# Attention phase, Vector stream: two-half inverse norms interleaved with other work, rank dealing and one normalisation moved, a wider normed-output buffer

A Trainium2 kernel in raw Bass, reviewed for correctness before it was run.

## The reference

~~~python
import numpy as np
import jax
import jax.numpy as jnp
def _softmax(x, axis=-1):
    return jax.nn.softmax(x, axis=axis)
def _gelu(x):
    return jax.nn.gelu(x, approximate=True)
def _silu(x):
    return jax.nn.silu(x)
def _sigmoid(x):
    return jax.nn.sigmoid(x)
def _layernorm(x, axis=-1, eps=1e-05):
    m = jnp.mean(x, axis=axis, keepdims=True)
    v = jnp.var(x, axis=axis, keepdims=True)
    return (x - m) / jnp.sqrt(v + eps)
def _scatter_add(tgt, idx, src, axis=0):
    return tgt.at[idx].add(src)
def _segment_sum(src, seg, n):
    return jax.ops.segment_sum(src, seg, n)
kernel_name = 'mk_recurrent_d1_jaxref_r8_b737e2'
def setup_inputs(seed: int=0):
    np.random.seed(seed)
    _w = jnp.asarray
    def _L0_attn_setup():
        import jax, jax.numpy as jnp
        import numpy as np
        import math
        EMB = 256
        HEADS = 16
        HEAD_DIM = EMB // HEADS
        SCALE = math.sqrt(HEAD_DIM)
        def srms_norm(x, eps_min=1e-12):
            d = x.shape[-1]
            xf = x.astype(jnp.float32)
            norm = jnp.linalg.norm(xf * (1.0 / math.sqrt(d)), axis=-1, keepdims=True)
            norm = jnp.maximum(norm, eps_min)
            return (xf / norm).astype(x.dtype)
        key = jax.random.key(seed)
        ks = jax.random.split(key, 6)
        x = jax.random.normal(ks[0], (4, 512, EMB), dtype=jnp.float32)
        std = 1.0 / math.sqrt(EMB)
        Wq = jax.random.normal(ks[1], (EMB, EMB), dtype=jnp.float32) * std
        Wk = jax.random.normal(ks[2], (EMB, EMB), dtype=jnp.float32) * std
        Wv = jax.random.normal(ks[3], (EMB, EMB), dtype=jnp.float32) * std
        Wu = jax.random.normal(ks[4], (EMB, EMB), dtype=jnp.float32) * std
        Wo = jax.random.normal(ks[5], (EMB, EMB), dtype=jnp.float32) * std
        return {'x': x, 'Wq': Wq, 'Wk': Wk, 'Wv': Wv, 'Wu': Wu, 'Wo': Wo}
    _L0_attn_in = _L0_attn_setup()
    def _L0_ffn_setup():
        import jax, jax.numpy as jnp
        import numpy as np
        TOP_K = 4
        def _silu_and_mul(gu):
            g, u = jnp.split(gu, 2, axis=-1)
            return jax.nn.silu(g) * u
        key = jax.random.key(seed)
        ks = jax.random.split(key, 7)
        H, E, I, Is = (256, 16, 176, 704)
        s = 0.02
        return {'hidden_states': jax.random.normal(ks[0], (4, 128, H), dtype=jnp.float32), 'gate_w': jax.random.normal(ks[1], (E, H), dtype=jnp.float32) * s, 'sgate_w': jax.random.normal(ks[2], (1, H), dtype=jnp.float32) * s, 'w13': jax.random.normal(ks[3], (E, 2 * I, H), dtype=jnp.float32) * s, 'w2': jax.random.normal(ks[4], (E, H, I), dtype=jnp.float32) * s, 'shared_gate_up_w': jax.random.normal(ks[5], (2 * Is, H), dtype=jnp.float32) * s, 'shared_down_w': jax.random.normal(ks[6], (H, Is), dtype=jnp.float32) * s}
    _L0_ffn_in = _L0_ffn_setup()
    _d = {'L0_attn_x': _L0_attn_in['x'], 'L0_attn_Wq': _L0_attn_in['Wq'], 'L0_attn_Wk': _L0_attn_in['Wk'], 'L0_attn_Wv': _L0_attn_in['Wv'], 'L0_attn_Wu': _L0_attn_in['Wu'], 'L0_attn_Wo': _L0_attn_in['Wo'], 'L0_ffn_gate_w': _L0_ffn_in['gate_w'], 'L0_ffn_sgate_w': _L0_ffn_in['sgate_w'], 'L0_ffn_w13': _L0_ffn_in['w13'], 'L0_ffn_w2': _L0_ffn_in['w2'], 'L0_ffn_shared_gate_up_w': _L0_ffn_in['shared_gate_up_w'], 'L0_ffn_shared_down_w': _L0_ffn_in['shared_down_w']}
    _x0 = _d['L0_attn_x']
    _d['L0_attn_x'] = jax.random.normal(jax.random.fold_in(jax.random.key(seed), 1), (4, 1024, 256), dtype=_x0.dtype)
    del _x0
    return _d
def reference(L0_attn_x, L0_attn_Wq, L0_attn_Wk, L0_attn_Wv, L0_attn_Wu, L0_attn_Wo, L0_ffn_gate_w, L0_ffn_sgate_w, L0_ffn_w13, L0_ffn_w2, L0_ffn_shared_gate_up_w, L0_ffn_shared_down_w):
    def _L0_attn_ref(x, Wq, Wk, Wv, Wu, Wo):
        import jax, jax.numpy as jnp
        import numpy as np
        import math
        EMB = 256
        HEADS = 16
        HEAD_DIM = EMB // HEADS
        SCALE = math.sqrt(HEAD_DIM)
        def srms_norm(x, eps_min=1e-12):
            d = x.shape[-1]
            xf = x.astype(jnp.float32)
            norm = jnp.linalg.norm(xf * (1.0 / math.sqrt(d)), axis=-1, keepdims=True)
            norm = jnp.maximum(norm, eps_min)
            return (xf / norm).astype(x.dtype)
        B, L, D = x.shape
        H, dh = (HEADS, HEAD_DIM)
        q = (x @ Wq).reshape(B, L, H, dh).transpose(0, 2, 1, 3)
        k = (x @ Wk).reshape(B, L, H, dh).transpose(0, 2, 1, 3)
        v = (x @ Wv).reshape(B, L, H, dh).transpose(0, 2, 1, 3)
        u = (x @ Wu).reshape(B, L, H, dh).transpose(0, 2, 1, 3)
        q = jax.nn.relu(q) / SCALE
        k = jax.nn.relu(k) / SCALE
        u = jax.nn.silu(u)
        kv = jnp.einsum('bhlk,bhlv->bhkv', k, v)
        out = jnp.einsum('bhlk,bhkv->bhlv', q, kv)
        out = srms_norm(out) * u
        out = out.transpose(0, 2, 1, 3).reshape(B, L, D)
        return out @ Wo
    def _L0_ffn_ref(hidden_states, gate_w, sgate_w, w13, w2, shared_gate_up_w, shared_down_w):
        import jax, jax.numpy as jnp
        import numpy as np
        TOP_K = 4
        def _silu_and_mul(gu):
            g, u = jnp.split(gu, 2, axis=-1)
            return jax.nn.silu(g) * u
        B, S, H = hidden_states.shape
        x = hidden_states.reshape(-1, H)
        E = gate_w.shape[0]
        shared = _silu_and_mul(x @ shared_gate_up_w.T) @ shared_down_w.T
        shared = shared * jax.nn.sigmoid(x @ sgate_w.T)
        router_logits = x @ gate_w.T
        routing_weights = jax.nn.softmax(router_logits.astype(jnp.float32), axis=-1)
        topk_w, topk_ids = jax.lax.top_k(routing_weights, TOP_K)
        def body(acc, ew):
            w13_e, w2_e, e = ew
            coef = jnp.sum(jnp.where(topk_ids == e, topk_w, 0.0), axis=-1)
            h = _silu_and_mul(x @ w13_e.T)
            acc = acc + (h @ w2_e.T).astype(jnp.float32) * coef[:, None]
            return (acc, None)
        init = jnp.zeros((x.shape[0], H), dtype=jnp.float32)
        sparse_out, _ = jax.lax.scan(body, init, (w13, w2, jnp.arange(E)))
        out = shared + sparse_out.astype(x.dtype)
        return out.reshape(B, S, H)
    x = L0_attn_x
    xn = _layernorm(x, axis=-1)
    s = _L0_attn_ref(xn, L0_attn_Wq, L0_attn_Wk, L0_attn_Wv, L0_attn_Wu, L0_attn_Wo)
    g = _silu(_L0_ffn_ref(xn, L0_ffn_gate_w, L0_ffn_sgate_w, L0_ffn_w13, L0_ffn_w2, L0_ffn_shared_gate_up_w, L0_ffn_shared_down_w))
    x = x + s * g
    return x
_drawn_inputs = setup_inputs
def setup_inputs(seed=0):
    import zlib
    import numpy as np
    out = dict(_drawn_inputs(seed))
    spreads = {}
    factors = {'L0_attn_Wq': 8.0,
     'L0_attn_Wk': 8.0,
     'L0_attn_Wv': 8.0,
     'L0_attn_Wu': 8.0,
     'L0_attn_Wo': 8.0,
     'L0_ffn_gate_w': 8.0,
     'L0_ffn_sgate_w': 8.0,
     'L0_ffn_w13': 8.0,
     'L0_ffn_w2': 8.0,
     'L0_ffn_shared_gate_up_w': 8.0,
     'L0_ffn_shared_down_w': 8.0}
    for name, (base, spread) in spreads.items():
        noise = np.random.default_rng([zlib.crc32(name.encode()), seed]).standard_normal(out[name].shape)
        drawn = base * np.exp(spread * noise) if base else spread * noise
        out[name] = jnp.asarray(drawn.astype(out[name].dtype))
    for name, factor in factors.items():
        out[name] = (out[name] * factor).astype(out[name].dtype)
    return out
~~~

## The kernel before

This version passed the check below.

Parts that the change does not touch are left out, as marked.

~~~python
from contextlib import ExitStack
import concourse.bass as bass
from concourse import mybir
ALU = mybir.AluOpType
ACT = mybir.ActivationFunctionType
AX = mybir.AxisListType
F32 = mybir.dt.float32
R32 = mybir.dt.float32r
I32 = mybir.dt.int32
P = 128
HALF = P // 2
H = 256
KC = H // P
T = 256
S = T // P
HEAD = 16
E = 16
I = 176
SHARED = 4
NE = E + SHARED
IR = I - P
EPS = 1e-5
TOPK = 4
NONE = -3.0e38
MAGIC = float(0x5F3759DF)
CK, CV, CU, CG, CQ = 0, 256, 512, 768, 786
NG = CQ - CG
NPROJ = CQ + 256
NUP = 3 * P
CD = KC * NUP
NW = CD + 2 * H
NTOKENS = 4096
MAXTILE = NTOKENS * TOPK // T + E
MINTILE = NTOKENS * TOPK // T
NTILE = MAXTILE + 4
KI, KM, KL, KE, KR = 0, P, 2 * P, 3 * P, 3 * P + E
NCONST = KR + NTILE
def build(nc, x, wproj, wo, wffn, consts, out):
    NT = out.shape[0] // P
    NU = NT // S
    NB = 4
    UB = NU // NB
    TB = UB * S
    CAP = NU * T + T
    with ExitStack() as top:
        def psum(name, ctx, banks=1):
            return ctx.enter_context(nc.psum_tensor(name, [P, banks * 512], F32))
        def sem(name, ctx):
            return ctx.enter_context(nc.semaphore(name))
        def sb(name, shape, dt, ctx):
            return ctx.enter_context(nc.sbuf_tensor(name, shape, dt))
        xg = nc.dram_tensor("xg", (E * CAP, H), F32, kind="Internal").ap()
        yg = nc.dram_tensor("yg", (MAXTILE * T, H), F32, kind="Internal").ap()
        xnd = nc.dram_tensor("xnd", (NU * T, H), F32, kind="Internal").ap()
# ... lines 55 to 58 left out
        route = {
            "logit": sb("logit", [P, NT, 1 + E], F32, top),
            "slot": sb("slot", [P, NT, E], F32, top),
            "slot4": sb("slot4", [P, NT, TOPK], F32, top),
            "shift": sb("shift", [P, E], F32, top),
            "count": sb("count", [P, E], F32, top),
            "count_i": sb("count_i", [P, E], I32, top),
            "first": sb("first", [P, E + 1], I32, top),
            "tile_row": sb("tile_row", [P, NTILE], I32, top),
            "row4": sb("row4", [P, NT, TOPK], I32, top),
            "weight": sb("weight", [P, TOPK, NT], F32, top),
            "gate": sb("gate", [P, NT], F32, top),
        }
        x_v = x.rearrange("(n s p) h -> n p s h", s=S, p=P)
        out_v = out.rearrange("(n s p) h -> n p s h", s=S, p=P)
        attention(nc, sb, psum, sem, x_v, wproj, wo, consts, xnd, xg, yg, xT_hi, xT_lo, s_sb, route, ident, NT, NB, UB, TB, CAP)
        with ExitStack() as mid:
            wsh_hi = sb("wsh_hi", [P, SHARED, NW], R32, mid)
            wsh_lo = sb("wsh_lo", [P, SHARED, NW], R32, mid)
            routed_experts(nc, sb, psum, sem, wffn, consts, xg, yg, route, wsh_hi, wsh_lo, ident, NT, CAP)
            shared_and_finish(nc, sb, psum, sem, wsh_hi, wsh_lo, x_v, yg, xT_hi, xT_lo, s_sb, route, out_v, NT, NU)
def rsqrt_steps(nc, link, v, vh, i32, y, t):
    link(nc.vector.tensor_scalar(i32, v.bitcast(I32), 1, None, ALU.logical_shift_right))
    nc.vector.tensor_scalar(vh, v, -0.5, None, ALU.mult)
    link(nc.vector.tensor_scalar(y.bitcast(I32), i32, -1.0, MAGIC, ALU.mult, ALU.add))
    for _ in range(3):
        link(nc.vector.tensor_tensor(t, vh, y, ALU.mult))
        link(nc.vector.tensor_tensor(t, t, y, ALU.mult))
        link(nc.vector.scalar_tensor_tensor(out=y, in0=t, scalar=1.5, in1=y, op0=ALU.add, op1=ALU.mult))
RSQRT_LINKS = 11
def attention(nc, sb, psum, sem, x_v, wproj, wo, consts, xnd, xg, yg, xT_hi, xT_lo, s_sb, route, ident, NT, NB, UB, TB, CAP):
    DEAL = 16 * TOPK * TB
    with ExitStack() as ctx:
        mask = sb("mask", [P, P], F32, ctx)
        wp_raw = sb("wp_raw", [P, KC * NPROJ], F32, ctx)
        wp_hi = sb("wp_hi", [P, KC, NPROJ], R32, ctx)
        wp_lo = sb("wp_lo", [P, KC, NPROJ], R32, ctx)
        wo_sb = sb("wo_sb", [P, KC * H], F32, ctx)
        xin = sb("xin", [P, 2, S, H], F32, ctx)
        xn = sb("xn", [P, 2, S, H], F32, ctx)
        xs_hi = sb("xs_hi", [P, 2, KC, T], R32, ctx)
        xs_lo = sb("xs_lo", [P, 2, KC, T], R32, ctx)
        stats = sb("stats", [P, S, 6], F32, ctx)
        mv = sb("mv", [P, S, 2], F32, ctx)
        var = sb("var", [P, S], F32, ctx)
        varh = sb("varh", [P, S], F32, ctx)
        vari = sb("vari", [P, S], I32, ctx)
        rstd = sb("rstd", [P, S], F32, ctx)
        vart = sb("vart", [P, S], F32, ctx)
        k_sb = sb("k_sb", [P, S, H], F32, ctx)
        v_sb = sb("v_sb", [P, S, H], F32, ctx)
        q_sb = sb("q_sb", [P, KC, UB * T], F32, ctx)
        kvm = sb("kvm", [P, KC, P], F32, ctx)
        u_sb = sb("u_sb", [P, TB, H], F32, ctx)
        sq = sb("sq", [P, 2, H], F32, ctx)
        ms = sb("ms", [P, TB * HEAD], F32, ctx)
        msh = sb("msh", [P, TB * HEAD], F32, ctx)
        msi = sb("msi", [P, TB * HEAD], I32, ctx)
        mst = sb("mst", [P, TB * HEAD], F32, ctx)
        rn = sb("rn", [P, TB * HEAD], F32, ctx)
        at = sb("at", [P, 2, H], F32, ctx)
        aT = sb("aT", [P, 2, KC, P], F32, ctx)
        lg = sb("lg", [P, TB, 25], F32, ctx)
        top8 = sb("top8", [P, TB, 8], F32, ctx)
        rp = sb("rp", [P, TB, 24], F32, ctx)
        tri = sb("tri", [P, P], F32, ctx)
        ones = sb("ones", [P, P], F32, ctx)
        ebase = sb("ebase", [P, E], F32, ctx)
        chosen = sb("chosen", [P, TB, E], F32, ctx)
        before = sb("before", [P, E], F32, ctx)
        slots = sb("slots", [P, TB, E], F32, ctx)
        slot8 = sb("slot8", [P, TB, 8], F32, ctx)
        row_b = sb("row_b", [P, TB, TOPK], I32, ctx)
        zero = sb("zero", [P, S, H], F32, ctx)
        start = sb("start", [P, NTILE], F32, ctx)
        tmp = {"tile_i": sb("tile_i", [P, E], I32, ctx), "tiles": sb("tiles", [P, E], F32, ctx),
               "firstf": sb("firstf", [P, E + 1], F32, ctx), "step": sb("step", [P, E], F32, ctx),
               "cmp": u_sb[:, :, :].rearrange("p t h -> p (t h)")[:, 0:NTILE * E].rearrange("p (g e) -> p g e", e=E),
               "row": sb("row", [P, NTILE], F32, ctx), "cap": CAP}
        xrow = wp_raw[:, 0:TB * H].rearrange("p (t h) -> p t h", t=TB)
# ... lines 139 to 142 left out
        psA = [psum(f"psA{i}", ctx) for i in range(2)]
        psT = [psX, psQ]
        s_w = sem("a_w", ctx)
        w_hi_done = sem("a_w_hi", ctx)
# ... lines 147 to 163 left out
        sq_ready = sem("a_sq_ready", ctx)
        p_done = sem("a_p_done", ctx)
        at_ready = sem("a_at_ready", ctx)
        aT_ps = sem("a_aT_ps", ctx)
        aT_ready = sem("a_aT_ready", ctx)
        s_ps = sem("a_s_ps", ctx)
# ... lines 170 to 182 left out
        shift_ready = sem("a_shift_ready", ctx)
        dve_own = sem("a_dve_own", ctx)
        dve_passed = sem("a_dve_passed", ctx)
        pool_passed = sem("a_pool_passed", ctx)
        sp_passed = sem("a_sp_passed", ctx)
        with nc.Block() as block:
            @block.sync
            def _(sp):
# ... lines 191 to 206 left out
                with sp.Fori(0, NB) as b:
                    for u in range(UB):
                        n, p = b * UB + u, u % 2
                        sp.wait_ge(xn_ready, n + 1)
                        sp.dma_start(xnd[bass.ds(n * T, T), :].rearrange("(s p) h -> p s h", p=P), xn[:, p]).then_inc(xn_stored[p], 16)
# ... lines 212 to 215 left out
                    for p in range(2):
                        sp.wait_ge(xn_stored[p], b * (16 * UB // 2) + 16 * UB // 2 + 16)
                        sp.sem_inc(sp_passed, 1)
                    for i in range((MAXTILE - MINTILE) // NB):
# ... lines 220 to 230 left out
                for p in range(2):
                    sp.wait_ge(x_copied[p], 32 * (NB * UB // 2) + 16)
                    sp.wait_ge(x_in[p], 16 * (NB * UB // 2 + 1))
            @block.gpsimd
            def _(pool):
                nc.gpsimd.memset(zero[:, :, :], 0.0)
                nc.gpsimd.memset(ones[:, :], 1.0).then_inc(consts_set, 1)
                with pool.Fori(0, NB) as b:
# ... lines 239 to 241 left out
                    for t in range(TB):
                        for k in range(TOPK):
                            nc.gpsimd.indirect_dma_start(
                                xg, bass.IndirectOffsetOnAxis(ap=row_b[:, t, k:k + 1].bitcast(mybir.dt.uint32), axis=0),
                                xrow[:, t, :], None).then_inc(dealt, 16)
                    pool.wait_ge(dealt, b * DEAL + DEAL)
                    pool.sem_inc(rows_free, 1)
            @block.scalar
            def _(act):
# ... lines 251 to 256 left out
                with act.Fori(0, NB) as b:
                    for u in range(UB):
                        n, p = b * UB + u, u % 2
                        for s in range(S):
                            act.wait_ge(kv_ps, n * S + s + 1)
                            nc.scalar.activation(k_sb[:, s], psKV[s][:, 0:H], ACT.Relu)
                            nc.scalar.copy(v_sb[:, s], psKV[s][:, H:2 * H]).then_inc(kv_ready, 1)
                        for s in range(S):
                            act.wait_ge(ug_ps, n * S + s + 1)
                            nc.scalar.activation(u_sb[:, u * S + s, :], psUG[s][:, 0:H], ACT.Silu).then_inc(u_ready, 1)
                        act.wait_ge(xT_ps, n + 2)
                        act.wait_ge(x_copied[1 - p], b * (32 * UB // 2) + 32 * ((u + 1) // 2) + 16)
                        nc.scalar.copy(xs_hi[:, 1 - p].rearrange("p k t -> p (k t)"), psX[:, :]).then_inc(xh_ready, 1)
                        act.wait_ge(q_ps, n + 1)
                        nc.scalar.activation(q_sb[:, :, u * T:(u + 1) * T],
                                             psQ[:, :].rearrange("p (k t) -> p k t", k=KC), ACT.Relu).then_inc(q_ready, 1)
                    for t in range(TB):
                        act.wait_ge(o_ps, b * TB + t + 1)
                        nc.scalar.activation(sq[:, t % 2], psKV[t % 2][:, 0:H], ACT.Square).then_inc(sq_ready, 1)
                    def head_out(t):
                        act.wait_ge(s_ps, b * TB + t + 1)
                        nc.scalar.copy(s_sb[:, bass.ds(b * TB + t, 1), :].rearrange("p o h -> p (o h)"),
                                       psUG[t % 2][:, 0:H]).then_inc(s_done, 1)
                    for t in range(TB):
                        act.wait_ge(aT_ps, b * TB + t + 1)
                        nc.scalar.copy(aT[:, t % 2].rearrange("p k t -> p (k t)"), psT[t % 2][:, 0:H]).then_inc(aT_ready, 1)
                        if t:
                            head_out(t - 1)
                    head_out(TB - 1)
            @block.vector
            def _(dve):
                count = [0, 0]
                def link(ins):
                    ins.then_inc(dve_own, 1)
                    count[1] += 1
                    dve.wait_ge(dve_own, count[0] + count[1])
                def normalise(m_in, p, stored=None):
                    dve.wait_ge(x_in[p], m_in)
                    for s in range(S):
                        last = nc.vector.bn_stats(stats[:, s, :], xin[:, p, s, :])
                    link(last)
                    dve.sem_inc(dve_passed, 1)
                    for s in range(S):
                        last = nc.vector.bn_aggr(mv[:, s, :], stats[:, s, :])
                    link(last)
                    link(nc.vector.tensor_scalar(var[:, :], mv[:, :, 1], EPS, None, ALU.add))
                    rsqrt_steps(nc, link, var[:, :], varh[:, :], vari[:, :], rstd[:, :], vart[:, :])
                    if stored is not None:
                        dve.wait_ge(xn_stored[p], stored)
                    for s in range(S):
                        last = nc.vector.tensor_scalar(xn[:, p, s, :], xin[:, p, s, :], mv[:, s, 0:1],
                                                       rstd[:, s:s + 1], ALU.subtract, ALU.mult)
                    last.then_inc(xn_ready, 1)
                def split_x(p):
                    nc.vector.tensor_tensor(xs_lo[:, p].rearrange("p k t -> p (k t)"), psX[:, :],
                                            f32(xs_hi[:, p].rearrange("p k t -> p (k t)")), ALU.subtract).then_inc(xs_ready, 1)
                nc.vector.sem_inc(unit_out, 1)
                nc.vector.sem_inc(rank_read, 1)
                nc.vector.memset(lg[:, :, :], NONE)
                normalise(16, 0)
                dve.wait_ge(w_hi_done, 1)
                nc.vector.tensor_tensor(wp_lo[:, :, :].rearrange("p k n -> p (k n)"), wp_raw[:, :],
                                        f32(wp_hi[:, :, :].rearrange("p k n -> p (k n)")), ALU.subtract).then_inc(w_done, 1)
                dve.wait_ge(s_w, 112)
                nc.vector.tensor_copy(before[:, :], ebase[:, :])
                dve.wait_ge(xh_ready, 1)
                split_x(0)
                normalise(16, 1)
                LINKS0 = count[1]
                links_per_seq = UB * (3 + RSQRT_LINKS) + 3 + (1 + RSQRT_LINKS) + 2
                with dve.Fori(0, NB) as b:
                    count[0], count[1] = LINKS0 + b * links_per_seq, 0
                    for u in range(UB):
                        n, p = b * UB + u, u % 2
                        for s in range(S):
                            dve.wait_ge(u_ready, n * S + s + 1)
                            last = nc.vector.tensor_copy(lg[:, u * S + s, 0:17], psUG[s][:, H:H + 17])
                        last.then_inc(unit_out, 1)
                        dve.wait_ge(xh_ready, n + 2)
                        split_x(1 - p)
                        normalise(b * (16 * UB // 2) + 16 * (u // 2 + 2), p, b * (16 * UB // 2) + 16 * (u // 2 + 1) + 16)
                    dve.wait_ge(kva_ps, b * UB + UB)
                    for c in range(KC):
                        last = nc.vector.tensor_tensor(kvm[:, c], psA[c][:, 0:P], mask[:, :], ALU.mult)
                    last.then_inc(kvb_ready, 1)
                    for t in range(TB):
                        last = nc.vector.max(top8[:, t, :], lg[:, t, 1:17])
                    link(last)
                    link(nc.vector.memset(top8[:, :, 4:8], NONE))
                    dve.sem_inc(dve_passed, 1)
                    for t in range(TB):
                        last = nc.vector.match_replace(rp[:, t, :], top8[:, t, :], lg[:, t, 1:25], NONE)
                    link(last)
                    nc.vector.tensor_tensor(chosen[:, :, :], rp[:, :, 0:E], lg[:, :, 1:17], ALU.not_equal).then_inc(chosen_ready, 1)
                    nc.vector.tensor_copy(route["logit"][:, bass.ds(b * TB, TB), :], lg[:, :, 0:17])
                    for t in range(TB):
                        dve.wait_ge(sq_ready, b * TB + t + 1)
                        last = nc.vector.tensor_reduce(ms[:, t * HEAD:(t + 1) * HEAD],
                                                       sq[:, t % 2].rearrange("p (h d) -> p h d", d=HEAD), AX.X, ALU.add)
                        nc.vector.tensor_tensor(u_sb[:, t, :], psKV[t % 2][:, 0:H], u_sb[:, t, :], ALU.mult).then_inc(p_done, 1)
                        if t == TB - 1:
                            dve.wait_ge(p_done, b * TB + TB)
                    link(nc.vector.tensor_scalar(ms[:, :], ms[:, :], 1.0 / HEAD, 1e-24, ALU.mult, ALU.max))
                    rsqrt_steps(nc, link, ms[:, :], msh[:, :], msi[:, :], rn[:, :], mst[:, :])
                    def deal():
                        dve.wait_ge(rank_ps, b + 1)
                        nc.vector.tensor_tensor(slots[:, :, :], psA[0][:, 0:TB * E].rearrange("p (t e) -> p t e", e=E),
                                                chosen[:, :, :], ALU.mult)
                        nc.vector.tensor_copy(before[:, :], psA[0][:, TB * E:(TB + 1) * E]).then_inc(rank_read, 1)
                        dve.wait_ge(rank_read, b + 2)
                        dve.sem_inc(dve_passed, 1)
                        nc.vector.tensor_tensor(route["count"][:, :], before[:, :], ebase[:, :], ALU.subtract)
                        nc.vector.tensor_tensor(route["count_i"][:, :], before[:, :], ebase[:, :],
                                                ALU.subtract).then_inc(counts_ready, 1)
                        for t in range(TB):
                            last = nc.vector.max(slot8[:, t, :], slots[:, t, :])
                        link(last)
                        dve.wait_ge(rows_free, b + 1)
                        dve.sem_inc(dve_passed, 1)
                        nc.vector.tensor_scalar(row_b[:, :, :], slot8[:, :, 0:TOPK], 1.0, None, ALU.subtract).then_inc(rows_ready, 1)
                        nc.vector.tensor_copy(route["slot4"][:, bass.ds(b * TB, TB), :], slot8[:, :, 0:TOPK])
                        link(nc.vector.tensor_copy(route["slot"][:, bass.ds(b * TB, TB), :], slots[:, :, :]))
                    for t in range(TB):
                        if t >= 2:
                            dve.wait_ge(aT_ps, b * TB + t - 1)
                        nc.vector.tensor_tensor(
                            at[:, t % 2].rearrange("p (h d) -> p h d", d=HEAD),
                            u_sb[:, t, :].rearrange("p (h d) -> p h d", d=HEAD),
                            rn[:, t * HEAD:(t + 1) * HEAD].unsqueeze(2).broadcast_to([P, HEAD, HEAD]),
                            ALU.mult).then_inc(at_ready, 1)
                        if t == 1:
                            deal()
                    assert count[1] == links_per_seq, count[1]
                count[0], count[1] = LINKS0 + NB * links_per_seq, 0
                dve.wait_ge(s_w, 112)
                tile_tables(nc, link, start, ebase, route, tmp).then_inc(shift_ready, 1)
            @block.tensor
            def _(pe):
                def transpose_x(p):
                    for k in range(KC):
                        for s in range(S):
                            last = nc.tensor.transpose(psX[:, k * T + s * P:k * T + (s + 1) * P],
                                                       xn[:, p, s, k * P:(k + 1) * P], ident[:, :])
                    last.then_inc(xT_ps, 1)
                def products(out, lhs, rhs):
                    i = 0
                    for k in range(len(lhs)):
                        (ah, al), (bh, bl) = lhs[k], rhs[k]
                        for a, c in ((ah, bh), (ah, bl), (al, bh)):
                            last = nc.tensor.matmul(out, a, c, start=i == 0, stop=i == 3 * len(lhs) - 1)
                            i += 1
                    return last
# ... lines 409 to 414 left out
                with pe.Fori(0, NB) as b:
                    for u in range(UB):
                        n, p = b * UB + u, u % 2
                        def xcols(k, a, n):
                            return xs_hi[:, p, k, a:a + n], xs_lo[:, p, k, a:a + n]
# ... lines 420 to 426 left out
                        for s in range(S):
                            for k in range(KC):
                                (xh, xl), (wh, wl) = xcols(k, s * P, P), wcols(k, CU, H + NG)
                                nc.tensor.matmul(psUG[s][:, 0:H + NG], xh, wh, start=k == 0, stop=False)
                                nc.tensor.matmul(psUG[s][:, 0:H + NG], xh, wl, start=False, stop=False)
                                nc.tensor.matmul(psUG[s][:, H:H + NG], xl, wl[:, H:H + NG], start=False, stop=False,
                                                 skip_group_check=True)
                                last = nc.tensor.matmul(psUG[s][:, 0:H + NG], xl, wh, start=False, stop=k == KC - 1)
                            last.then_inc(ug_ps, 1)
                        pe.wait_ge(xn_ready, n + 2)
# ... lines 437 to 446 left out
                        for s in range(S):
                            for c in range(KC):
                                kk = slice(c * P, (c + 1) * P)
                                last = nc.tensor.matmul(psA[c][:, 0:P], k_sb[:, s, kk], v_sb[:, s, kk],
                                                        start=u == 0 and s == 0, stop=u == UB - 1 and s == S - 1)
                        last.then_inc(kva_ps, 1)
                    def ranks():
                        pe.wait_ge(chosen_ready, b + 1)
                        pe.wait_ge(consts_set, 1)
                        slots_ps = psA[0][:, 0:TB * E].rearrange("p (t e) -> p t e", e=E)
                        nc.tensor.matmul(slots_ps, tri[:, :], chosen[:, :, :], start=True, stop=False)
                        for t in range(TB - 1):
                            nc.tensor.matmul(slots_ps[:, t + 1:TB, :], ones[:, :],
                                             chosen[:, t:t + 1, :].broadcast_to([P, TB - 1 - t, E]), start=False, stop=False)
                        nc.tensor.matmul(slots_ps, ident[:, :], before[:, :].unsqueeze(1).broadcast_to([P, TB, E]),
                                         start=False, stop=True)
                        for t in range(TB):
                            nc.tensor.matmul(psA[0][:, TB * E:(TB + 1) * E], ones[:, :], chosen[:, t, :], start=t == 0, stop=False)
                        nc.tensor.matmul(psA[0][:, TB * E:(TB + 1) * E], ident[:, :], before[:, :], start=False,
                                         stop=True).then_inc(rank_ps, 1)
                    pe.wait_ge(kvb_ready, b + 1)
                    pe.wait_ge(q_ready, b * UB + UB)
                    for t in range(TB):
                        if t >= 2:
                            pe.wait_ge(p_done, b * TB + t - 1)
                        for c in range(KC):
                            last = nc.tensor.matmul(psKV[t % 2][:, c * P:(c + 1) * P], q_sb[:, c, t * P:(t + 1) * P],
                                                    kvm[:, c], start=True, stop=True)
                        last.then_inc(o_ps, 1)
                        if t == 1:
                            ranks()
                    def head_out(t):
                        pe.wait_ge(aT_ready, b * TB + t + 1)
                        if t >= 2:
                            pe.wait_ge(s_done, b * TB + t)
                        for k in range(KC):
                            last = nc.tensor.matmul(psUG[t % 2][:, 0:H], aT[:, t % 2, k], wo_sb[:, k * H:(k + 1) * H],
                                                    start=k == 0, stop=k == KC - 1)
                        last.then_inc(s_ps, 1)
                    for t in range(TB):
                        pe.wait_ge(at_ready, b * TB + t + 1)
                        for k in range(KC):
                            last = nc.tensor.transpose(psT[t % 2][:, k * P:(k + 1) * P], at[:, t % 2, k * P:(k + 1) * P],
                                                       ident[:, :])
                        last.then_inc(aT_ps, 1)
                        if t:
                            head_out(t - 1)
                    head_out(TB - 1)
def f32(ap):
    return ap.bitcast(F32)
class Ffn:
    def __init__(self, tag, sb, psum, sem, ctx, split):
        self.split = split
        self.sg0 = sb(tag + "sg0", [P, T], F32, ctx)
        self.sgm = sb(tag + "sgm", [P, T], F32, ctx)
        self.h0 = sb(tag + "h0", [P, T], F32, ctx)
        self.hm = sb(tag + "hm", [P, T], F32, ctx)
        self.h0_hi = sb(tag + "h0_hi", [P, split * T], R32, ctx)
        self.h0_lo = sb(tag + "h0_lo", [P, split * T], R32, ctx)
        self.hm_s = sb(tag + "hm_s", [P, split * T], R32, ctx)
        self.psM = psum(tag + "psM", ctx, 2)
# ... lines 508 to 517 left out
    def bank(r):
        return slice(r * 512, r * 512 + T) if isinstance(r, int) else bass.ds(r * 512, T)
    @staticmethod
    def half(r):
        return slice(r * T, (r + 1) * T) if isinstance(r, int) else bass.ds(r * T, T)
    def start_vector(self, nc):
        nc.vector.sem_inc(self.hm_made, 2)
        nc.vector.sem_inc(self.h0_made, 2)
        nc.vector.sem_inc(self.hl_ready, 2)
    def start_tensor(self, pe):
        pe.sem_inc(self.down_ps, self.split)
    def up(self, nc, pe, q, r, w_hi, w_lo, x_hi, x_lo, between=lambda c: None):
        for c, pair in ((1, self.psM), (0, self.psG), (2, self.psU)):
            pe.wait_ge(self.hm_made if c == 1 else self.h0_made, q + 1)
            i = 0
            for k in range(KC):
                cols = slice(k * NUP + c * P, k * NUP + (c + 1) * P)
                for w, xx in ((w_hi, x_hi), (w_hi, x_lo), (w_lo, x_hi)):
                    last = nc.tensor.matmul(pair[:, self.bank(r)], w[:, cols], xx(k), start=i == 0, stop=i == 5)
                    i += 1
            last.then_inc(self.up_ps, 1)
            between(c)
    def down(self, nc, pe, q, b, w_hi, w_lo, out, first=True, last_of_sum=True):
        pe.wait_ge(self.hl_ready, q * 2 + 4)
        d0, d1 = slice(CD, CD + H), slice(CD + H, NW)
        ops = ((self.hm_s, w_hi, d1), (self.hm_s, w_lo, d1),
               (self.h0_hi, w_hi, d0), (self.h0_hi, w_lo, d0), (self.h0_lo, w_hi, d0))
        for s in range(S):
            for i, (h, w, d) in enumerate(ops):
                at = slice(b * T + s * P, b * T + (s + 1) * P)
                last = nc.tensor.matmul(out[s], h[:, at], w[:, d], start=first and i == 0,
                                        stop=last_of_sum and i == len(ops) - 1)
        last.then_inc(self.down_ps, 1)
    def gate_rest(self, nc, act, q, r):
# ... lines 552 to 565 left out
    def hidden_rest(self, nc, dve, q, r):
        dve.wait_ge(self.sg_ready, q * 2 + 1)
        dve.wait_ge(self.hl_ready, q * 2 + 1)
        nc.vector.tensor_tensor(self.hm[0:HALF, :], self.psM[HALF:P, self.bank(r)], self.sgm[0:HALF, :],
                                ALU.mult).then_inc(self.hm_made, 1)
    def low_rest(self, nc, dve, q, b):
        dve.wait_ge(self.hh_ready, q * 2 + 1)
        nc.vector.tensor_tensor(self.hm_s[HALF:P, self.half(b)], self.hm[0:HALF, :], f32(self.hm_s[0:HALF, self.half(b)]),
                                ALU.subtract).then_inc(self.hl_ready, 1)
    def hidden0(self, nc, dve, q, r):
        dve.wait_ge(self.up_ps, q * 3 + 3)
        dve.wait_ge(self.sg_ready, q * 2 + 2)
        dve.wait_ge(self.hl_ready, q * 2 + 2)
        nc.vector.tensor_tensor(self.h0[:, :], self.psU[:, self.bank(r)], self.sg0[:, :], ALU.mult).then_inc(self.h0_made, 1)
    def low0(self, nc, dve, q, b):
        dve.wait_ge(self.hh_ready, q * 2 + 2)
        nc.vector.tensor_tensor(self.h0_lo[:, self.half(b)], self.h0[:, :], f32(self.h0_hi[:, self.half(b)]),
                                ALU.subtract).then_inc(self.hl_ready, 1)
def tile_tables(nc, link, consts_sb, ebase, route, tmp):
    tile_i, tiles, firstf, step, cmp, row = (tmp[k] for k in ("tile_i", "tiles", "firstf", "step", "cmp", "row"))
    start = consts_sb[:, :]
    link(nc.vector.tensor_scalar(tile_i[:, :], route["count"][:, :], T - 1.0, None, ALU.add))
    link(nc.vector.tensor_scalar(tile_i[:, :], tile_i[:, :], T.bit_length() - 1, None, ALU.logical_shift_right))
    link(nc.vector.tensor_scalar(tiles[:, :], tile_i[:, :], 1.0, None, ALU.max))
    link(nc.vector.memset(firstf[:, 0:1], 0.0))
    for e in range(E):
        link(nc.vector.tensor_tensor(firstf[:, e + 1:e + 2], firstf[:, e:e + 1], tiles[:, e:e + 1], ALU.add))
    link(nc.vector.tensor_copy(route["first"][:, :], firstf[:, :]))
    link(nc.vector.tensor_scalar(step[:, :], tiles[:, :], -float(T), float(tmp["cap"]), ALU.mult, ALU.add))
    link(nc.vector.tensor_scalar(firstf[:, :], firstf[:, :], float(T), None, ALU.mult))
    link(nc.vector.tensor_tensor(cmp[:, :, :], start.unsqueeze(2).broadcast_to([P, NTILE, E]),
                                 firstf[:, 1:E + 1].unsqueeze(1).broadcast_to([P, NTILE, E]), ALU.is_ge))
    link(nc.vector.tensor_tensor(cmp[:, :, :], cmp[:, :, :], step[:, :].unsqueeze(1).broadcast_to([P, NTILE, E]), ALU.mult))
    link(nc.vector.tensor_reduce(row[:, :], cmp[:, :, :], AX.X, ALU.add))
    link(nc.vector.tensor_tensor(row[:, :], row[:, :], start, ALU.add))
    link(nc.vector.tensor_scalar(cmp[:, :, 0], start, firstf[:, E:E + 1], None, ALU.is_lt))
    link(nc.vector.tensor_tensor(route["tile_row"][:, :], row[:, :], cmp[:, :, 0], ALU.mult))
    return nc.vector.tensor_tensor(route["shift"][:, :], firstf[:, 0:E], ebase[:, :], ALU.subtract)
def chosen_tables(nc, dve, link, route, ex, pick, lmax, den, shifted, ex_ready):
    logits = route["logit"][:, :, 1:1 + E]
    NT = lmax.shape[1]
# ... lines 607 to 634 left out
def routed_experts(nc, sb, psum, sem, wffn, consts, xg, yg, route, wsh_hi, wsh_lo, ident, NT, CAP):
    with ExitStack() as ctx:
        RING = 4
# ... lines 638 to 682 left out
        with nc.Block() as block:
# ... lines 684 to 783 left out
            def _(dve):
                n_own = [0]
                def link(ins):
                    ins.then_inc(own, 1)
                    n_own[0] += 1
                    dve.wait_ge(own, n_own[0])
# ... lines 790 to 798 left out
                def low_x(g):
                    cols = bass.ds((g % 2) * T, T)
                    dve.wait_ge(xh_ready, g + 1)
                    nc.vector.tensor_tensor(x_lo[:, :, cols], psX[:, :].rearrange("p (k t) -> p k t", k=KC),
                                            f32(x_hi[:, :, cols]), ALU.subtract).then_inc(xs_ready, 1)
                def tile(g):
                    r = g % 2
# ... lines 806 to 820 left out
            def _(pe):
                ffn.start_tensor(pe)
                def transpose(g):
# ... lines 824 to 828 left out
                    last.then_inc(xT_ps, 1)
                def up(g, p, down_before=None):
                    pe.wait_ge(xs_ready, g + 1)
                    cols = bass.ds((g % 2) * T, T)
                    def between(c):
                        if c == 1:
                            transpose(g + 1)
# ... lines 836 to 854 left out
def shared_and_finish(nc, sb, psum, sem, wsh_hi, wsh_lo, x_v, yg, xT_hi, xT_lo, s_sb, route, out_v, NT, NU):
    with ExitStack() as ctx:
# ... lines 857 to 875 left out
        GATHER = 16 * S * TOPK
        with nc.Block() as block:
# ... lines 878 to 944 left out
            def _(dve):
# ... lines 946 to 950 left out
                PER_UNIT = S * TOPK
                def scalar_of(ap, t):
                    return ap[:, bass.ds(t, 1)]
                def step(n, j, before=None, middle=None, end=None):
                    q, r = n * SHARED + j, j % 2
                    if before:
# ... lines 957 to 964 left out
                    ffn.low0(nc, dve, q, r)
                def add(m, p, m_in, i):
                    k, s = divmod(i, S)
                    if k == 0:
# ... lines 969 to 972 left out
                    nc.vector.scalar_tensor_tensor(out=f[:, s, :], in0=ye[:, p, s, k, :],
                                                   scalar=scalar_of(weight[:, k, :], m * S + s),
                                                   in1=f[:, s, :], op0=ALU.mult, op1=ALU.add).then_inc(own, 1)
                def sum_ready(m):
                    dve.wait_ge(own, m * PER_UNIT + PER_UNIT)
                    dve.sem_inc(f_ready, 1)
                def product(m):
                    dve.wait_ge(fg_ready, m + 2)
                    nc.vector.tensor_tensor(fg[:, :, :], fg[:, :, :], s_sb[:, bass.ds(m * S, S), :], ALU.mult).then_inc(passed["dve"], 1)
                def result(m, p, m_in):
                    dve.wait_ge(passed["dve"], m + 1)
                    dve.wait_ge(x_in[p], m_in)
                    dve.wait_ge(y_out[p], m_in)
                    nc.vector.tensor_tensor(yo[:, p], fg[:, :, :], xf[:, p], ALU.add).then_inc(yo_ready, 1)
                def unit(n, i, p):
                    if isinstance(n, int) and n < 2:
# ... lines 989 to 1037 left out
def kernel(**inputs):
# ... lines 1039 to 1043 left out
    B, L, _ = x.shape
# ... lines 1045 to 1065 left out
    NTOK = B * L
    consts = np.concatenate([
        np.eye(P), (head[:, None] == head[None, :]) / float(HEAD), np.triu(np.ones((P, P)), 1),
        np.tile(1.0 + np.arange(E) * (NTOK + T), (P, 1)),
        np.tile(np.arange(NTILE) * float(T), (P, 1))], 1).astype(np.float32)
# ... lines 1071 to 1073 left out
    args = [nc.dram_tensor(n, v.shape, mybir.dt.from_np(v.dtype), kind="ExternalInput").ap() for n, v in arrays.items()]
    out = nc.dram_tensor("out", (B * L, H), F32, kind="ExternalOutput").ap()
# ... lines 1076 to 1079 left out
~~~

## The change

The change fills the Vector engine's wait gaps in the attention tail. The inverse-norm chain over eight token tiles is split into two halves. The second half's mean squares run inside the first half's link waits, and the first half's normed outputs run inside the second half's. The rank dealing moves ahead of both chains, the last unit's layer norm moves to the end of each sequence, and `at` gets one slot per tile so that the Vector engine no longer waits for the transposes.

~~~diff
--- before.py
+++ after.py
@@ -76,16 +76,18 @@
             wsh_hi = sb("wsh_hi", [P, SHARED, NW], R32, mid)
             wsh_lo = sb("wsh_lo", [P, SHARED, NW], R32, mid)
             routed_experts(nc, sb, psum, sem, wffn, consts, xg, yg, route, wsh_hi, wsh_lo, ident, NT, CAP)
             shared_and_finish(nc, sb, psum, sem, wsh_hi, wsh_lo, x_v, yg, xT_hi, xT_lo, s_sb, route, out_v, NT, NU)
-def rsqrt_steps(nc, link, v, vh, i32, y, t):
-    link(nc.vector.tensor_scalar(i32, v.bitcast(I32), 1, None, ALU.logical_shift_right))
+def rsqrt_steps(nc, link, v, vh, i32, y, t, between=lambda i: None):
+    def then(ins, i):
+        link(ins, lambda: between(i))
     nc.vector.tensor_scalar(vh, v, -0.5, None, ALU.mult)
-    link(nc.vector.tensor_scalar(y.bitcast(I32), i32, -1.0, MAGIC, ALU.mult, ALU.add))
-    for _ in range(3):
-        link(nc.vector.tensor_tensor(t, vh, y, ALU.mult))
-        link(nc.vector.tensor_tensor(t, t, y, ALU.mult))
-        link(nc.vector.scalar_tensor_tensor(out=y, in0=t, scalar=1.5, in1=y, op0=ALU.add, op1=ALU.mult))
+    then(nc.vector.tensor_scalar(i32, v.bitcast(I32), 1, None, ALU.logical_shift_right), 0)
+    then(nc.vector.tensor_scalar(y.bitcast(I32), i32, -1.0, MAGIC, ALU.mult, ALU.add), 1)
+    for i in range(3):
+        then(nc.vector.tensor_tensor(t, vh, y, ALU.mult), 3 * i + 2)
+        then(nc.vector.tensor_tensor(t, t, y, ALU.mult), 3 * i + 3)
+        then(nc.vector.scalar_tensor_tensor(out=y, in0=t, scalar=1.5, in1=y, op0=ALU.add, op1=ALU.mult), 3 * i + 4)
 RSQRT_LINKS = 11
 def attention(nc, sb, psum, sem, x_v, wproj, wo, consts, xnd, xg, yg, xT_hi, xT_lo, s_sb, route, ident, NT, NB, UB, TB, CAP):
     DEAL = 16 * TOPK * TB
     with ExitStack() as ctx:
@@ -115,9 +117,9 @@
         msh = sb("msh", [P, TB * HEAD], F32, ctx)
         msi = sb("msi", [P, TB * HEAD], I32, ctx)
         mst = sb("mst", [P, TB * HEAD], F32, ctx)
         rn = sb("rn", [P, TB * HEAD], F32, ctx)
-        at = sb("at", [P, 2, H], F32, ctx)
+        at = sb("at", [P, TB, H], F32, ctx)
         aT = sb("aT", [P, 2, KC, P], F32, ctx)
         lg = sb("lg", [P, TB, 25], F32, ctx)
         top8 = sb("top8", [P, TB, 8], F32, ctx)
         rp = sb("rp", [P, TB, 24], F32, ctx)
@@ -285,12 +287,15 @@
                     head_out(TB - 1)
             @block.vector
             def _(dve):
                 count = [0, 0]
-                def link(ins):
+                def link(ins, meanwhile=None):
                     ins.then_inc(dve_own, 1)
                     count[1] += 1
-                    dve.wait_ge(dve_own, count[0] + count[1])
+                    made = count[0] + count[1]
+                    if meanwhile:
+                        meanwhile()
+                    dve.wait_ge(dve_own, made)
                 def normalise(m_in, p, stored=None):
                     dve.wait_ge(x_in[p], m_in)
                     for s in range(S):
                         last = nc.vector.bn_stats(stats[:, s, :], xin[:, p, s, :])
@@ -322,20 +327,23 @@
                 dve.wait_ge(xh_ready, 1)
                 split_x(0)
                 normalise(16, 1)
                 LINKS0 = count[1]
-                links_per_seq = UB * (3 + RSQRT_LINKS) + 3 + (1 + RSQRT_LINKS) + 2
+                links_per_seq = UB * (3 + RSQRT_LINKS) + 3 + 2 * (1 + RSQRT_LINKS) + 2
                 with dve.Fori(0, NB) as b:
                     count[0], count[1] = LINKS0 + b * links_per_seq, 0
+                    def normalise_next(u):
+                        normalise(b * (16 * UB // 2) + 16 * (u // 2 + 2), u % 2, b * (16 * UB // 2) + 16 * (u // 2 + 1) + 16)
                     for u in range(UB):
                         n, p = b * UB + u, u % 2
                         for s in range(S):
                             dve.wait_ge(u_ready, n * S + s + 1)
                             last = nc.vector.tensor_copy(lg[:, u * S + s, 0:17], psUG[s][:, H:H + 17])
                         last.then_inc(unit_out, 1)
                         dve.wait_ge(xh_ready, n + 2)
                         split_x(1 - p)
-                        normalise(b * (16 * UB // 2) + 16 * (u // 2 + 2), p, b * (16 * UB // 2) + 16 * (u // 2 + 1) + 16)
+                        if u < UB - 1:
+                            normalise_next(u)
                     dve.wait_ge(kva_ps, b * UB + UB)
                     for c in range(KC):
                         last = nc.vector.tensor_tensor(kvm[:, c], psA[c][:, 0:P], mask[:, :], ALU.mult)
                     last.then_inc(kvb_ready, 1)
@@ -348,17 +356,25 @@
                         last = nc.vector.match_replace(rp[:, t, :], top8[:, t, :], lg[:, t, 1:25], NONE)
                     link(last)
                     nc.vector.tensor_tensor(chosen[:, :, :], rp[:, :, 0:E], lg[:, :, 1:17], ALU.not_equal).then_inc(chosen_ready, 1)
                     nc.vector.tensor_copy(route["logit"][:, bass.ds(b * TB, TB), :], lg[:, :, 0:17])
-                    for t in range(TB):
+                    def mean_square(t):
                         dve.wait_ge(sq_ready, b * TB + t + 1)
-                        last = nc.vector.tensor_reduce(ms[:, t * HEAD:(t + 1) * HEAD],
-                                                       sq[:, t % 2].rearrange("p (h d) -> p h d", d=HEAD), AX.X, ALU.add)
+                        nc.vector.tensor_reduce(ms[:, t * HEAD:(t + 1) * HEAD],
+                                                sq[:, t % 2].rearrange("p (h d) -> p h d", d=HEAD), AX.X, ALU.add)
                         nc.vector.tensor_tensor(u_sb[:, t, :], psKV[t % 2][:, 0:H], u_sb[:, t, :], ALU.mult).then_inc(p_done, 1)
-                        if t == TB - 1:
-                            dve.wait_ge(p_done, b * TB + TB)
-                    link(nc.vector.tensor_scalar(ms[:, :], ms[:, :], 1.0 / HEAD, 1e-24, ALU.mult, ALU.max))
-                    rsqrt_steps(nc, link, ms[:, :], msh[:, :], msi[:, :], rn[:, :], mst[:, :])
+                    def normed(t):
+                        nc.vector.tensor_tensor(
+                            at[:, t].rearrange("p (h d) -> p h d", d=HEAD),
+                            u_sb[:, t, :].rearrange("p (h d) -> p h d", d=HEAD),
+                            rn[:, t * HEAD:(t + 1) * HEAD].unsqueeze(2).broadcast_to([P, HEAD, HEAD]),
+                            ALU.mult).then_inc(at_ready, 1)
+                    def inverse_norms(g, between):
+                        cols = slice(g * TB // 2 * HEAD, (g + 1) * TB // 2 * HEAD)
+                        dve.wait_ge(p_done, b * TB + (g + 1) * TB // 2)
+                        dve.sem_inc(dve_passed, 1)
+                        link(nc.vector.tensor_scalar(ms[:, cols], ms[:, cols], 1.0 / HEAD, 1e-24, ALU.mult, ALU.max))
+                        rsqrt_steps(nc, link, ms[:, cols], msh[:, cols], msi[:, cols], rn[:, cols], mst[:, cols], between)
                     def deal():
                         dve.wait_ge(rank_ps, b + 1)
                         nc.vector.tensor_tensor(slots[:, :, :], psA[0][:, 0:TB * E].rearrange("p (t e) -> p t e", e=E),
                                                 chosen[:, :, :], ALU.mult)
@@ -375,18 +391,17 @@
                         dve.sem_inc(dve_passed, 1)
                         nc.vector.tensor_scalar(row_b[:, :, :], slot8[:, :, 0:TOPK], 1.0, None, ALU.subtract).then_inc(rows_ready, 1)
                         nc.vector.tensor_copy(route["slot4"][:, bass.ds(b * TB, TB), :], slot8[:, :, 0:TOPK])
                         link(nc.vector.tensor_copy(route["slot"][:, bass.ds(b * TB, TB), :], slots[:, :, :]))
-                    for t in range(TB):
-                        if t >= 2:
-                            dve.wait_ge(aT_ps, b * TB + t - 1)
-                        nc.vector.tensor_tensor(
-                            at[:, t % 2].rearrange("p (h d) -> p h d", d=HEAD),
-                            u_sb[:, t, :].rearrange("p (h d) -> p h d", d=HEAD),
-                            rn[:, t * HEAD:(t + 1) * HEAD].unsqueeze(2).broadcast_to([P, HEAD, HEAD]),
-                            ALU.mult).then_inc(at_ready, 1)
-                        if t == 1:
-                            deal()
+                    HT = TB // 2
+                    for t in range(HT):
+                        mean_square(t)
+                    deal()
+                    inverse_norms(0, lambda i: mean_square(HT + i // 2) if i % 2 == 0 and i // 2 < HT else None)
+                    inverse_norms(1, lambda i: normed(i // 2) if i % 2 == 0 and i // 2 < HT else None)
+                    for t in range(HT, TB):
+                        normed(t)
+                    normalise_next(UB - 1)
                     assert count[1] == links_per_seq, count[1]
                 count[0], count[1] = LINKS0 + NB * links_per_seq, 0
                 dve.wait_ge(s_w, 112)
                 tile_tables(nc, link, start, ebase, route, tmp).then_inc(shift_ready, 1)
@@ -485,9 +500,9 @@
                         last.then_inc(s_ps, 1)
                     for t in range(TB):
                         pe.wait_ge(at_ready, b * TB + t + 1)
                         for k in range(KC):
-                            last = nc.tensor.transpose(psT[t % 2][:, k * P:(k + 1) * P], at[:, t % 2, k * P:(k + 1) * P],
+                            last = nc.tensor.transpose(psT[t % 2][:, k * P:(k + 1) * P], at[:, t, k * P:(k + 1) * P],
                                                        ident[:, :])
                         last.then_inc(aT_ps, 1)
                         if t:
                             head_out(t - 1)
~~~

## The check

The check is the build for the chip, then a run in the instruction-level simulator with its race detector on. The run must end, and the outputs must be finite and agree with the reference within bounds. The ways it can end:

A. it passes
B. a data race: two accesses to the same memory (SBUF, PSUM or DRAM) that nothing orders, a PSUM bank conflict among them
C. a semaphore race: a wait that different increments can meet, or an increment or clear that is not ordered with a wait and can change what the wait sees
D. deadlock or hang: instructions wait on each other for ever, whether the build finds the cycle, the simulator stops, or the run times out
E. NaN or inf turns up in an output or on the way
F. wrong values: finite, but they differ from the reference by more than the check allows
G. a read of memory that was never written or still holds another tile's data, or an access out of bounds
H. the build refuses the kernel: no space, an operand or instruction that the hardware rules do not allow, or a check of the builder such as low-precision accumulation
I. the chip stops the program with an error

## The review, before the run

Sizes: NT=32, NU=16, NB=4, UB=4, TB=8, HT=4.

**Link counts.** `rsqrt_steps` numbers its links 0, 1, then 2..10, which makes 11 and matches `RSQRT_LINKS`. Per sequence there are 4 normalisations (three in the loop, one at the end) of 14 links. Add 3 for the top-k, two inverse norms of 12 and 2 in `deal`, for 85. `links_per_seq` gives 4\*14+3+24+2 = 85. `made` is fixed before `meanwhile()` runs, and neither `mean_square` nor `normed` calls `link`, so no wait is shifted.

**Order inside the chain.** `vh` now precedes the linked shift. The wait on that later instruction covers it, as the wait on `y` did before.

**Callbacks.** `i` = 0, 2, 4, 6 gives tiles 4..7 for `mean_square` and 0..3 for `normed`; `i` = 8 and 10 give nothing. All eight tiles are covered once and `at_ready` rises in tile order.

**`ms`, `rn` halves.** `cols` is 0:64 and 64:128. While the first chain works on 0:64, the reduces write 64:128. While the second writes `rn` 64:128, `normed(0..3)` reads 0:64, already closed by link 10 of the first chain. `inverse_norms` waits for `p_done` at b\*8+4 and b\*8+8, with exactly that many increments already issued.

**`psKV`, `sq`.** The PE waits `p_done, b * TB + t - 1` before overwriting `psKV[t % 2]`, and ACT overwrites `sq[t % 2]` only after the matching `o_ps`. Each reduce is issued before its `p_done` product. Tiles 4..7 need only earlier products, so there is no cycle.

**`deal` moved earlier.** It needs `rank_ps`, issued by the PE after tile 1. That needs `chosen_ready`, already given. `rows_free, b + 1` concerns the previous deal, as before. The ranks bank `psA[0]` is not rewritten in this sequence.

**`at` without the `aT_ps` wait.** Within a sequence each tile has its own slot. Across sequences, the transpose of tile t raises `aT_ps`, ACT raises `aT_ready`, and the PE waits for it in `head_out`. The PE then runs the next sequence's products and raises `kva_ps`, which the Vector engine waits for before its next `normed`. The old code already relied on this for tiles 0 and 1.

**`u_sb`.** ACT rewrites it only after a new `ug_ps`. The PE reaches that after all eight `at_ready` waits, so after every `normed` read. The alias `cmp` is written after the loop by the same engine, behind many links.

**Deferred normalisation.** At u=3 it raises `xn_ready` to 4b+6. The PE first needs 4(b+1)+2 = 4b+6 in unit 0 of the next sequence, and its u=3 transpose needs only 4b+5, given at u=2. SP's stores in this sequence need at most 4b+4. The normalisation itself waits for `x_in[1]` at 32b+48 and `xn_stored[1]` at 32b+48, both raised by SP without it. At b=3 the load target is 144, the same total SP waits for at the end.

**`psX`, `psQ` reuse.** The split reads `psX` before any `at_ready`, and `head_out` waits for `aT_ready` before a bank is transposed into again.

**Space.** `at` grows by 6144 bytes per partition. The attention buffers come to about 88 KB. With `s_sb`, the routing tables and, pessimistically, both `xT` arrays in SBUF at 32 KiB each, the total is about 193 KB. The Trainium skill's SBUF page leaves about 208 KiB per partition.

**Numerics.** The arithmetic is unchanged, only split by columns. The slices are bitcast between 4-byte types.

**Least trusted place.** `dve_passed` now rises 9 times per sequence instead of 7. No shown line waits for it, and its placement directly after waits suggests a marker. A counted wait in an omitted SP or Pool line would break. Next comes the deferred normalisation, whose SP side is partly omitted, although the shown totals fix one load per unit.

Chances: A 87%, B 4%, C 2%, D 4%, E 0.5%, F 1%, G 0.5%, H 1%, I 0%.

Forecast: A

## The result

The version failed with a data race.

~~~text
RaceCondition: Single-core race (core 0)
READ(lg) without proper synchronization with prior op WRITE(lg) which is DVE instruction #109, but this READ is only synchronized with DVE instructions through #108.
Prior Instruction I-950 : DVE TensorCopy wait:S[a_u_ready]>=R[DVE_tmp_947] out=[dt.float32@lg_set+150:[[200, 128], [1, 17]]] in=[dt.float32@psUG0_set+256:[[512, 128], [1, 17]]] 
Current Instruction I-968 : DVE Max out=[dt.float32@top8_set+48:[[64, 128], [1, 8]]] in=[dt.float32@lg_set+151:[[200, 128], [1, 16]]] 
~~~

## The repair

A later version passed the same check. Against the failing version:

~~~diff
--- before.py
+++ after.py
@@ -337,18 +337,20 @@
                         n, p = b * UB + u, u % 2
                         for s in range(S):
                             dve.wait_ge(u_ready, n * S + s + 1)
                             last = nc.vector.tensor_copy(lg[:, u * S + s, 0:17], psUG[s][:, H:H + 17])
                         last.then_inc(unit_out, 1)
                         dve.wait_ge(xh_ready, n + 2)
                         split_x(1 - p)
                         if u < UB - 1:
                             normalise_next(u)
+                    dve.wait_ge(unit_out, b * UB + (UB + 1))
+                    dve.sem_inc(dve_passed, 1)
                     dve.wait_ge(kva_ps, b * UB + UB)
                     for c in range(KC):
                         last = nc.vector.tensor_tensor(kvm[:, c], psA[c][:, 0:P], mask[:, :], ALU.mult)
                     last.then_inc(kvb_ready, 1)
                     for t in range(TB):
                         last = nc.vector.max(top8[:, t, :], lg[:, t, 1:17])
                     link(last)
                     link(nc.vector.memset(top8[:, :, 4:8], NONE))
                     dve.sem_inc(dve_passed, 1)
~~~

## Why

**The access.** The write is at `lg_set+150`. A row of `lg` is 25 floats per token tile, so this is tile 6: `nc.vector.tensor_copy(lg[:, u * S + s, 0:17], psUG[s][:, H:H + 17])` at u=3, s=0. The read starts at `lg_set+151` and writes `top8_set+48`, which is 6\*8. It is `last = nc.vector.max(top8[:, t, :], lg[:, t, 1:17])` at t=6. Both run on the Vector engine, and the detector does not accept program order alone.

**Counting to #109.** Count only the Vector engine's data instructions.
- One `normalise` has 2 `bn_stats`, 2 `bn_aggr`, 1 add of `EPS`, 12 in `rsqrt_steps` and 2 writes of `xn`, which makes 19.
- The prologue is memset 1, `normalise` 20, `wp_lo` 21, `before` 22, `split_x(0)` 23, `normalise` 42.
- Each of the units u=0 to u=2 of the first trip adds 2 copies, 1 split and 19, so u=0 ends at 64, u=1 at 86 and u=2 at 108.

#109 is therefore the u=3, s=0 copy at b=0, and #108 is the last `xn` write of the u=2 normalisation.

**Why the order stops at #108.** #108 raises `xn_ready` to 5. At u=3 the PE waits for `xn_ready, n + 2`, which is 5. ACT waits for `xT_ps, n + 2` and raises `xh_ready`, and the Vector engine waits for `xh_ready, n + 2`. That chain fits the tool's "through #108".

After the u=3 copies, the stream issues `split_x`, waits for `kva_ps`, does two `kvm` products and starts the maxima. The copies themselves raise only `unit_out`, through `last.then_inc(unit_out, 1)`, and before the maxima the Vector engine waited neither for `unit_out` nor for an increment of a later Vector instruction. The tool's statement shows that the `kva_ps` wait brings no later Vector instruction with it.

**What the change removed.** Before, `normalise(...)` ran at the end of every unit, u=3 included. It has 14 links, each a wait on `dve_own` raised by an instruction issued after the copies, so the first already closed them. `if u < UB - 1:` moves that call to the end of the sequence, and the fence goes with it. Tiles 0 to 5 stay covered by the normalisations at u=0..2. Tile 7 is in the same position as tile 6, but the run stopped at tile 6.

**The repair.** `dve.wait_ge(unit_out, b * UB + (UB + 1))` is the line that orders the maxima after the copies. `unit_out` starts at 1 and rises once per unit, so after u=3 of trip b it is exactly 4b+5. The s=1 copy raises it, and it was issued after the s=0 copy, so the wait covers both tiles. This is a cure: the reader now waits for the producer's completion.

`dve.sem_inc(dve_passed, 1)` does not order `lg`. It repeats a marker found after other waits, and no shown line waits for it. Whether the repair needs it to pass is not settled; the wait alone was not run.

The repair consists of these two lines only. The two half chains, the earlier `deal`, the wider `at` and the deferred normalisation therefore all stand in a version that passed.

## On a chip

Harm is unlikely but not excluded. The Trainium skill's page "VectorE: DVE Perf Modes" measures stale same-engine reads after a write on trn2 and says that one intervening Vector instruction removed them; between this copy and this read stand the s=1 copy, `split_x`, two products and six maxima. The page also says that AWS's compiler treats such a pair as needing a semaphore, and this kernel was not shown running on a chip.

## The review in hindsight

The review forecast A and gave B 4%. The step that went wrong is "Deferred normalisation": it follows `xn_ready`, `x_in[1]` and `xn_stored[1]`, all correctly, and treats the moved call only as a producer of `xn`. It assumes that nothing depended on the waits inside that call. `lg` appears nowhere in the review.

"Link counts" ends with "so no wait is shifted". That holds for the callbacks, but the change carries the 14 link waits of the u=3 normalisation past the top-k. The review had the needed rule in hand, since it writes of `vh` that "The wait on that later instruction covers it".

The code shows the gap. Reading from the u=3 `tensor_copy` into `lg` down to `nc.vector.max`, the Vector stream contains no `link` and no wait on `unit_out`. The only waits are `u_ready` for s=1, `xh_ready` and `kva_ps`; the shown `xh_ready` chain goes back only to the u=2 normalisation, and no shown line makes `u_ready` for s=1 or `kva_ps` depend on the u=3 copies.

The place named as least trusted, the count of `dve_passed`, was harmless: the passing version adds one more increment per sequence.

## What to carry to other kernels

When a block that contains waits is moved, list what its waits closed for the code around it, not only what the block itself reads and writes. For every buffer written before the old position and read after it on the same engine, find the wait that now orders the two. The Vector engine's program order is not accepted as that order. A total of links that agrees with the assertion says nothing about which accesses the links still separate.
